# A change to a kernel

A Trainium2 kernel in raw Bass. Each change is traced through the code before it is run; then its result is given, and at the end why.

## The inputs

From the reference program:

~~~python
kernel_name = 'mk_decoder_postln_d1_seqx_r4_b80d73'
~~~

The reference program's inputs, by name, type and shape:

~~~text
x: float32 [2, 1024, 256]
ctx_1024: float32 [2, 64, 256]
mask_BxS2_ik0: int32 [2, 64]
L0_attn_qkv_w: float32 [768, 256]
L0_attn_qkv_b: float32 [768]
L0_attn_out_w: float32 [256, 256]
L0_attn_out_b: float32 [256]
L0_xattn_Wq: float32 [256, 256]
L0_xattn_Wk: float32 [256, 256]
L0_xattn_Wv: float32 [256, 256]
L0_xattn_Wo: float32 [256, 256]
L0_ffn_router_w: float32 [256, 16]
L0_ffn_router_b: float32 [16]
L0_ffn_w1: float32 [16, 256, 512]
L0_ffn_b1: float32 [16, 512]
L0_ffn_w2: float32 [16, 512, 256]
L0_ffn_b2: float32 [16, 256]
~~~

## The kernel

This version passes the check below. Parts that the changes do not touch are left out, as marked.

~~~python
from contextlib import ExitStack
import concourse.bass as bass
from concourse import mybir
from concourse.alu_op_type import AluOpType as ALU
F32 = mybir.dt.float32
F32R = mybir.dt.float32r
I32 = mybir.dt.int32
U32 = mybir.dt.uint32
ACT = mybir.ActivationFunctionType
AX = mybir.AxisListType
ds = bass.ds
P = 128
B, S, D = 2, 1024, 256
KD = D // P
NT = B * S // P
TPB = S // P
HEADS, DK, SK = 16, 16, 64
HPC = P // DK
HALF = P // 2
HPT = HPC // 2
PAIRS = HEADS // 2
# ... lines 22 to 24 left out
E, K, I = 16, 4, 512
KI = I // P
CAP = B * S
SLOT = 256
# ... lines 29 to 31 left out
HOME = D + E
TOKENS = B * S
LEAST = (TOKENS * K) // SLOT
PAIRS_LEAST = LEAST // 2
PAIRS_MOST = (LEAST + E) // 2
# ... lines 37 to 43 stand in the diff
PAD = 8 - K
KEEP_OK, BV_OK, AL_OK, WVO_OK, VO_OK, TURNED_OK, KT_OK, SETUP_DVE = 2, 4, 5, 6, 8, 15, 17, 18
RAMP = 4
UNROLLED = 8
BIAS = 2
# ... lines 49 to 52 left out
def done(t):
    return t + 1 + BIAS
def tile_of(k):
    return 1 - k if isinstance(k, int) and k < 2 else k
def is_causal(t):
    return isinstance(t, int) and B <= t < 2 * B
def freed(t):
    return t + 1
# ... lines 61 to 68 left out
def pipeline(eng, n, stages, ramp=None, ramp_steps=0, ending=None, unrolled=0, written=0, drain=True):
    depth = max(skew for skew, _ in stages)
    first = max(depth + depth % 2 + 2, unrolled)
    pairs = (n - first - written) // 2
    def static(t):
        for skew, fn in ramp if t < ramp_steps else ending if ending and t > n else stages:
            if 0 <= t - skew < n:
                fn(t - skew, (t - skew) % 2, (t - skew) // 2)
    for t in range(first):
        static(t)
    if pairs > 0:
        with eng.Fori(first // 2, first // 2 + pairs) as i:
            for q in range(2):
                for skew, fn in stages:
                    par = (q - skew) % 2
                    half = (q - skew - par) // 2
                    fn(i * 2 + (q - skew), par, i + half)
    for t in range(first + 2 * max(pairs, 0), n + depth if drain else n + 1):
        static(t)
# ... lines 88 to 105 left out
def decoder_layer(nc, x, ctx, mask, qkv_w, qkv_b, out_w, out_b, wq, wk, wv, wo,
# ... lines 107 to 113 left out
    with ExitStack() as stack:
# ... lines 115 to 117 left out
        def count(name):
            s = sem(name)
            names.append(s)
            return s
        def sb(name, shape, dt=F32, where=stack):
            return where.enter_context(nc.sbuf_tensor(name, shape, dt))
        ps = stack.enter_context(nc.psum_tensor("ps", [P, 8, 512], F32))
# ... lines 125 to 136 left out
        mv = sb("mv", [P, 2, 2])
        ve = sb("ve", [P, 2])
# ... lines 139 to 157 left out
        def sbe(name, shape, dt=F32):
            return sb(name, shape, dt, early)
# ... lines 160 to 162 left out
        blk = sbe("blk", [P, HPC])
        mask_i = sbe("mask_i", [P, B, SK], I32)
        keep = sbe("keep", [P, B, SK])
        hide = sbe("hide", [P, B, SK])
        hide_r = sbe("hide_r", [P, B, KD * HPT, SK], F32R)
# ... lines 168 to 181 left out
        kb = sbe("kb", [P, B * KD, HPT, SK])
        vb = sbe("vb", [P, B, PAIRS, PAIR])
        heads_on = sbe("heads_on", [P, PAIR])
        prob = sbe("prob", [P, 2, S])
        nmax = sbe("nmax", [P, 2])
# ... lines 187 to 193 stand in the diff
        lmax = sbe("lmax", [P, 2])
        lexp = sbe("lexp", [P, 2, E])
        top = sbe("top", [P, 2, K])
        mx8 = sbe("mx8", [P, 2, 8 - K + 8])
        at8 = sbe("at8", [P, 2, 8])
# ... lines 199 to 205 left out
        n_qkv = sbs("n_qkv", [P, 3 * KD, D])
# ... lines 207 to 213 left out
        cT2 = sbs("cT2", [P, KD, B, 2, SK])
# ... lines 215 to 286 left out
        ld_out = sem("ld_out"); ld_qk = sem("ld_qk"); ld_v = sem("ld_v"); ld_wx = sem("ld_wx"); ld_c = sem("ld_c"); ld_zero = sem("ld_zero"); ld_b2 = sem("ld_b2"); ld_r = sem("ld_r")
        c_pool = sem("c_pool"); c_dve = sem("c_dve"); c_pe = sem("c_pe"); c_act = sem("c_act")
        passed = sem("passed")
        low_ok = sem("low_ok"); c_mm = sem("c_mm"); ident_0 = sem("ident_0"); ident_ok = sem("ident_ok"); mask_ok = sem("mask_ok"); kv_ok = sem("kv_ok"); z_ok = sem("z_ok")
        xT_ps = sem("xT_ps"); v_ps = sem("v_ps")
        vh = sem("vh"); vl = sem("vl"); xres = sem("xres"); xTh = sem("xTh"); xTl = sem("xTl")
        q_ps = count("q_ps"); qh = count("qh"); ql = count("ql"); s_ps = count("s_ps")
        mx = count("mx"); mxs = count("mxs"); ex = count("ex"); tp = count("tp"); pth = count("pth"); ptl = count("ptl")
        o_ps = count("o_ps"); ri = count("ri"); res = count("res"); bns = count("bns"); bna = count("bna")
# ... lines 296 to 302 stand in the diff
        x1a = count("x1a"); x1u = count("x1u"); lgb = count("lgb"); lmx = count("lmx")
        lex = count("lex"); l8 = count("l8"); lrest = count("lrest")
        lmk = count("lmk"); lws = count("lws"); lwi = count("lwi")
        pos_ps = count("pos_ps"); lcar = count("lcar"); lpm = count("lpm"); lat = count("lat")
        lidx = count("lidx")
# ... lines 308 to 310 left out
        f_w2 = [sem("f_w20"), sem("f_w21")]; lsh = count("lsh")
        w1h = count("w1h"); w1l = count("w1l"); w2h = count("w2h"); w2l = count("w2l")
        gt = count("gt"); gth = count("gth"); gtl = count("gtl"); hps = count("hps"); gel = count("gel")
        hh = count("hh"); hl = count("hl"); yps = count("yps"); yok = count("yok")
        st_y = [[sem(f"st_y{p}{c}") for c in range(2)] for p in range(2)]
        gel_part = sem("gel_part"); hh_part = sem("hh_part"); hl_part = sem("hl_part"); yok_part = sem("yok_part")
        hm = count("hm"); hmon = count("hmon"); hmrow = count("hmrow")
# ... lines 318 to 332 left out
        def store_tiles(q, half, src, a, size):
            q.dma_start(half[a * P:(a + size) * P, :].rearrange("(a p) d -> p a d", p=P), src[:, a:a + size, 0:D]).then_inc(ld_sum, 16)
        b1e = shT[0:EARLY_STEPS].rearrange("p a c -> p (a c)")
        block = stack.enter_context(nc.Block())
# ... lines 337 to 346 stand in the diff
            for n, w in enumerate((wq, wk, wv, wo)):
                sp.dma_start(n_x[:, n], w.rearrange("(k p) c -> p k c", p=P)).then_inc(ld_wx, 16)
            sp.dma_start(n_ctx[:], ctx.rearrange("b s d -> (b s) d")).then_inc(ld_wx, 16)
            sp.dma_start(rb[:], router_b.rearrange("(o e) -> o e", o=1).broadcast_to([P, E])).then_inc(ld_r, 16)
            for kc in range(KD):
                sp.dma_start(rw[:, kc], router_w[kc * P:(kc + 1) * P, :]).then_inc(ld_r, 16)
            for s in names:
                sp.sem_inc(s, BIAS)
            for s in (w1h, w1l, w2h, w2l, gtl, hh, hl, hmon):
                sp.sem_inc(s, EARLY_STEPS)
# ... lines 357 to 359 left out
            with sp.Fori(0, E * CAP // (4 * SLOT)) as i:
                sp.dma_start(xg_dram[ds(i * (4 * SLOT), 4 * SLOT), :].rearrange("(g p c) d -> p g c d", g=4, p=P),
                             zeros[:].unsqueeze(1).broadcast_to([P, 4, SLOT // P, RW])).then_inc(ld_zero, 16)
# ... lines 363 to 444 left out
        @block.gpsimd
        def _(pool):
            pool.memset(ident[:], 0.0).then_inc(ident_0, 1)
            pool.wait_ge(ident_0, 1)
# ... lines 449 to 455 stand in the diff
            pool.iota(thr_i[:], [[SLOT, CAP // SLOT]], base=1, channel_multiplier=0).then_inc(c_pool, 1)
            pool.iota(even_i[:], [[2, PAIRS_MOST]], base=0, channel_multiplier=0).then_inc(c_pool, 1)
            pool.iota(sid_i[:], [[1, 1]], base=-EARLY_STEPS, channel_multiplier=1).then_inc(c_pool, 1)
            pool.iota(sid1_i[:], [[1, EARLY_STEPS]], base=0, channel_multiplier=0).then_inc(c_pool, 1)
            pool.iota(column_i[:], [[1, P]], base=0, channel_multiplier=0).then_inc(c_pool, 1)
            pool.iota(tile0_i[:], [[P, NT]], base=0, channel_multiplier=0).then_inc(c_pool, 1)
            pool.memset(x_all[:, :, D:RW], 0.0).then_inc(c_pool, 1)
            pool.iota(home_i[:], [[P, NT]], base=0, channel_multiplier=1).then_inc(c_pool, 1)
# ... lines 464 to 466 left out
            pool.wait_ge(c_pool, 14)
            pool.affine_select(tri[:], tri[:], [[1, P]], ALU.is_gt, 0.0, base=0, channel_multiplier=-1).then_inc(c_pool, 1)
            pool.affine_select(blk[:], blk[:], [[-DK, HPC]], ALU.is_ge, 0.0, base=0, channel_multiplier=1).then_inc(c_pool, 1)
            pool.affine_select(trie[:], trie[:], [[1, E], [-1, E]], ALU.is_ge, 0.0, base=0, channel_multiplier=0).then_inc(c_pool, 1)
            pool.wait_ge(c_pool, 17)
            pool.affine_select(blk[:], blk[:], [[DK, HPC]], ALU.is_ge, 0.0, base=DK - 1, channel_multiplier=-1).then_inc(c_pool, 1)
            pool.tensor_copy(iota16[:], iota16i[:]).then_inc(c_pool, 1)
            pool.tensor_copy(thr[:], thr_i[:]).then_inc(c_pool, 1)
            pool.tensor_copy(even[:], even_i[:]).then_inc(c_pool, 1)
            pool.tensor_copy(sid[:], sid_i[:]).then_inc(c_pool, 1)
            pool.tensor_copy(sid1[:], sid1_i[:]).then_inc(c_pool, 1)
            pool.tensor_copy(column[:], column_i[:]).then_inc(c_pool, 1)
            pool.tensor_copy(tile0[:], tile0_i[:]).then_inc(c_pool, 1)
            pool.tensor_copy(x_all[:, :, HOME], home_i[:]).then_inc(c_pool, 1)
            pool.wait_ge(c_pool, 26)
            pool.tensor_scalar(taken[:, 1, 1], iota16[:], float(CAP), 1.0, ALU.mult, ALU.add).then_inc(c_pool, 1)
            pool.memset(zeros[:], 0.0).then_inc(c_pool, 1)
            pool.iota(spare_i[:], [[1, SLOT // P]], base=TOKENS, channel_multiplier=SLOT // P).then_inc(c_pool, 1)
            pool.memset(b2s[:], 0.0).then_inc(c_pool, 1)
            pool.wait_ge(c_pool, 30)
# ... lines 487 to 492 left out
            pool.tensor_scalar(hide[:], keep[:], -1.0, -HIDDEN / HALF, ALU.add, ALU.mult).then_inc(mask_ok, 1)
# ... lines 494 to 496 left out
            for b in range(B):
                pool.tensor_copy(hide_r[:, b], hide[:, b].unsqueeze(1).broadcast_to([P, KD * HPT, SK])).then_inc(mask_ok, 1)
            pool.wait_ge(c_dve, VO_OK)
            for t in range(NT // 2):
                pool.wait_ge(xT_ps, t + 1)
                pool.tensor_tensor(x_all[:, 2 * t:2 * t + 2, 0:D], x_all[:, 2 * t:2 * t + 2, 0:D], vo[:].unsqueeze(1).broadcast_to([P, 2, D]), ALU.add).then_inc(xres, 1)
            pool.wait_ge(c_dve, SETUP_DVE)
            kv = 0
            def kv_step(ins, kv):
                ins.then_inc(kv_ok, 1)
                pool.wait_ge(kv_ok, kv + 1)
                return kv + 1
            for b in range(B):
                for hc in range(KD):
                    for r in range(2):
                        rows = slice(r * HALF, (r + 1) * HALF)
                        kv = kv_step(pool.tensor_tensor(kb[rows, b * KD + hc], kt[rows, hc, b * SK:(b + 1) * SK].unsqueeze(1).broadcast_to([HALF, HPT, SK]),
                                                        blk[rows, r * HPT:(r + 1) * HPT].unsqueeze(2).broadcast_to([HALF, HPT, SK]), ALU.mult), kv)
                for a in range(2):
                    rows = slice(a * SK, (a + 1) * SK)
                    kv = kv_step(pool.tensor_copy(vb[rows, b, :, a * DK:(a + 1) * DK],
                                                  v_sb[rows, b].rearrange("p (g h d) -> p g h d", h=2, d=DK)[:, :, a]), kv)
# ... lines 519 to 524 stand in the diff
            def causal(t, p, k):
                if is_causal(t):
                    pool.wait_ge(first_ok, t - B + 1)
# ... lines 528 to 533 stand in the diff
                pool.indirect_dma_start(
                    out=xg_dram, out_offset=bass.IndirectOffsetOnAxis(ap=idx[:, t, r:r + 1], axis=0),
                    in_=x_all[:, p * TPB + tile_of(k)], in_offset=None).then_inc(sc_early if t < EARLY_TILES else sc_late, 16)
            def ready(t):
                pool.wait_ge(lidx, done(t))
                pool.wait_ge(lsh, done(t))
                pool.wait_ge(x2, done(t))
                pool.sem_inc(passed, 1)
# ... lines 542 to 566 left out
            def results(t, p, k):
# ... lines 568 to 574 left out
                pool.sem_inc(passed, 1)
                early = isinstance(t, int) and t < EARLY_STEPS
                for c in range(2):
                    pool.indirect_dma_start(
                        out=sums[p], out_offset=bass.IndirectOffsetOnAxis(ap=home_row1[:, t, c:c + 1] if early else home_row[:, p, c:c + 1], axis=0),
                        in_=yb1[:, t, c] if early else yb[:, p, c], in_offset=None, compute_op=ALU.add).then_inc(st_y[p][c], 16)
            def no_results(t, p, k):
                pass
            def results_halved(t, p, k):
# ... lines 584 to 586 left out
                for c in range(2):
# ... lines 588 to 591 left out
                    pool.sem_inc(passed, 1)
                    pool.indirect_dma_start(
                        out=sums[p], out_offset=bass.IndirectOffsetOnAxis(ap=home_row[:, p, c:c + 1], axis=0),
                        in_=yb[:, p, c], in_offset=None, compute_op=ALU.add).then_inc(st_y[p][c], 16)
# ... lines 596 to 598 left out
            for m in range(NT // 2):
# ... lines 600 to 602 left out
                pool.tensor_tensor(trstd[:, m % 2], tve[:, m % 2], mhalf[:].broadcast_to([P, 2]), ALU.pow).then_inc(erst, 1)
        @block.tensor
        def _(pe):
# ... lines 606 to 619 left out
            def values(t):
# ... lines 621 to 624 left out
                for a in range(2):
                    rows = slice((2 * t + a) * P, (2 * t + a + 1) * P)
# ... lines 627 to 635 left out
            def turn_context():
# ... lines 637 to 639 left out
                pe.wait_ge(c_pool, 1)
# ... lines 641 to 666 left out
            pe.wait_ge(ld_qk, 16)
            for kc in range(KD):
                for ko in range(KD):
                    mm = pe.matmul(ps[:, 6, kc * D:(kc + 1) * D], n_qkv[:, ko, kc * P:(kc + 1) * P],
                                   n_qkv[:, KD + ko], start=ko == 0, stop=ko == KD - 1)
# ... lines 672 to 675 left out
            for kc in range(KD):
                for ko in range(KD):
                    mm = pe.matmul(ps[:, 7, kc * D:(kc + 1) * D], n_qkv[:, 2 * KD + ko, kc * P:(kc + 1) * P],
# ... lines 679 to 684 left out
            for kc in range(KD):
                for ko in range(KD):
                    mm = pe.matmul(ps[:, 4, D + kc:D + kc + 1], n_qkv[:, KD + ko, kc * P:(kc + 1) * P],
# ... lines 688 to 736 left out
            pe.wait_ge(c_pool, POOL_SETUP)
            def turn_p(t, p, k):
                pe.wait_ge(ex, done(t))
                pe.wait_ge(ptl, freed(t) + 1)
                for kt in range(TPB):
                    mm = pe.transpose(ps[:, 4 + kt // 4, (kt % 4) * P:(kt % 4 + 1) * P],
                                      prob[:, p, kt * P:(kt + 1) * P], ident[:])
                mm.then_inc(tp, 1)
            def attend(t, p, k):
                pe.wait_ge(ptl, done(t))
                pe.wait_ge(pth, done(t))
                pe.wait_ge(x1c, freed(t))
# ... lines 749 to 756 left out
                pe.wait_ge(res, done(upto(t, 1)))
                for kc in range(KD):
                    mm = pe.transpose(ps[:, 7, D + kc * P:D + (kc + 1) * P], xs[:, p, kc * P:(kc + 1) * P], ident[:])
                mm.then_inc(t1, 1)
            def cquery(t, p, k):
# ... lines 762 to 767 stand in the diff
                bank = query_bank(t)
                for oc in range(KD):
                    for ic in range(KD):
                        mm = pe.matmul(ps[:, bank, oc * P:(oc + 1) * P], wqT[:, ic, oc * P:(oc + 1) * P],
                                       x1T[:, ic, ds(p * S + tile_of(k) * P, P)], start=ic == 0, stop=ic == KD - 1)
                mm.then_inc(cq_ps, 1)
            def cscores(t, p, k):
                if not (isinstance(t, int) and t < 2):
                    cscores_of(t, p, k)
            def cscores_of(t, p, k):
                pe.wait_ge(cqc, done(t))
# ... lines 779 to 785 stand in the diff
                for hc in range(KD):
                    for r in range(2):
                        rows = slice(r * HALF, (r + 1) * HALF)
                        mm = pe.matmul(ps[:, r, hc * D:(hc + 1) * D], cq[rows, p, hc], kb[rows, p * KD + hc].rearrange("p h k -> p (h k)"),
                                       start=False, stop=hc == KD - 1)
                mm.then_inc(cs_ps, 1)
            def cturn_p(t, p, k):
                pe.wait_ge(cex, done(t))
                pe.wait_ge(cpc, freed(t) + 1)
                for pair in range(PAIRS):
                    g = SCORED.index(pair)
                    mm = pe.transpose(ps[:, 2 + pair // PPC, (pair % PPC) * P:(pair % PPC + 1) * P],
                                      prob[:, p, g * P:(g + 1) * P], ident[:])
                    if pair == PPC - 1:
                        mm.then_inc(ctpa, 1)
                mm.then_inc(ctp, 1)
# ... lines 802 to 808 left out
            def cattend_first(t, p, k):
                pe.wait_ge(cpca, done(t))
                pe.wait_ge(co, freed(t) + 1)
                attended(0, p)
            def cattend_rest(t, p, k):
                pe.wait_ge(cpc, done(t))
                attended(1, p).then_inc(co_ps, 1)
# ... lines 816 to 820 left out
            def bias_sums(half):
                pe.wait_ge(sh_act, 2)
                for a in range(2):
                    for i in range(4):
                        rows = slice(2 * E * i, 2 * E * (i + 1))
# ... lines 826 to 828 left out
            def project(t, p, k):
                pe.wait_ge(co, done(t))
                if isinstance(t, int) and t == 0:
                    pe.wait_ge(x1c, done(NT - 1))
# ... lines 833 to 840 left out
            def positions(t, p, k):
# ... lines 842 to 855 left out
                    turn_x1(t, p, k)
                if isinstance(t, int) and t == NT - 3:
                    cquery_of(1, 1, 0)
                    cscores_of(0, 0, 0)
# ... lines 860 to 867 stand in the diff
                    pe.wait_ge(b1c, 1)
                else:
                    pe.wait_ge(gth, done(t - 1))
                for c in range(2):
                    for kc in range(KD):
                        mm = pe.transpose(ps[:, 4, kc * SLOT + c * P:kc * SLOT + (c + 1) * P],
                                          xg[:, p, c, kc * P:(kc + 1) * P], ident[:])
                mm.then_inc(gt, 1)
            def up_early(t, p, k, half):
                if half == 0:
# ... lines 878 to 884 stand in the diff
                        pe.wait_ge(gel, done(t - 2))
                for j in range(half * KI // 2, (half + 1) * KI // 2):
                    for kc in range(KD):
                        mm = pe.matmul(ps[:, 2 * p + half, (j % 2) * SLOT:(j % 2 + 1) * SLOT], w1f[:, p, kc, j * P:(j + 1) * P], gT1[:, p, kc],
# ... lines 889 to 922 left out
            at(cturn_p, NT - 1)
            at(turn_early, 0)
            at(up_early, 0, 0)
            at(positions, NT - 3)
            at(project, NT - 2)
            at(cattend_first, NT - 1)
            at(turn_early, 1)
            at(cattend_rest, NT - 1)
            at(up_early, 0, 1)
            at(up_early, 1, 0)
            at(positions, NT - 2)
            at(project, NT - 1)
# ... lines 935 to 937 left out
            at(positions, NT - 1)
# ... lines 939 to 1025 left out
        def _(act):
# ... lines 1027 to 1029 left out
            act.dma_start(bo[:], out_b.rearrange("(o d) -> o d", o=1).broadcast_to([P, D])).then_inc(ld_c, 16)
            act.dma_start(mask_i[:].rearrange("p b k -> p (b k)"),
                          mask.rearrange("b k -> (b k)").rearrange("(o n) -> o n", o=1).broadcast_to([P, B * SK])).then_inc(ld_c, 16)
# ... lines 1033 to 1047 left out
            def q_high_of(t, p, k):
                act.wait_ge(q_ps, done(k))
                act.wait_ge(s_ps, freed(t) + 1)
                for jc in range(KD):
                    ins = act.activation(q_h[:, jc].rearrange("p a c -> p (a c)"), ps[:, 6, jc * 2 * P:(jc + 1) * 2 * P], ACT.Identity,
                                         bias=u[:, jc:jc + 1])
                ins.then_inc(qh, 1)
# ... lines 1055 to 1072 left out
            def exps(t, p, k):
# ... lines 1074 to 1077 left out
                act.activation(prob[:, p], ps[:, score_bank(t, p):score_bank(t, p) + 2].rearrange("p b c -> p (b c)"), ACT.Exp,
                               bias=nmaxs[:, p:p + 1], scale=1.0 / 16.0, accum_out=rsum[:, p:p + 1]).then_inc(ex, 1)
            def x1_turned(t, p, k):
                act.wait_ge(t1, done(t))
                act.activation(x1T[:, :, ds(t * P, P)], ps[:, 7, D:2 * D].rearrange("p (k c) -> p k c", c=P),
                               ACT.Copy).then_inc(x1c, 1)
# ... lines 1084 to 1092 left out
            def p_out(t, p, k):
                act.wait_ge(ctpa, done(t))
                act.wait_ge(co_ps, freed(t) + 1)
                act.activation(cpT[:, 0:PAIRS // 2].rearrange("p k c -> p (k c)"), ps[:, 2], ACT.Copy).then_inc(cpca, 1)
                act.wait_ge(ctp, done(t))
                act.activation(cpT[:, PAIRS // 2:PAIRS].rearrange("p k c -> p (k c)"), ps[:, 3], ACT.Copy).then_inc(cpc, 1)
            def cexps(t, p, k):
# ... lines 1100 to 1107 stand in the diff
            def neg_max(t, p, k):
                act.wait_ge(l8, done(t))
                act.activation(lmax[:, p:p + 1], mx8[:, p, PAD:PAD + 1], ACT.Copy, scale=-1.0).then_inc(lmx, 1)
            def pack_shares(half):
                act.wait_ge(lsh, done(half * (NT // 2) + NT // 2 - 1))
                for a in range(2):
                    ins = act.activation(shares[:, half, a].rearrange("p (b j e) -> p b j e", b=B, e=2 * E),
                                         x_all[:].rearrange("p (b h j a) c -> p b h j a c", b=B, h=2, a=2)[:, :, half, :, a, D:RW], ACT.Copy)
                ins.then_inc(sh_in, 1)
# ... lines 1117 to 1119 left out
            def rexps(t, p, k):
                act.wait_ge(lmx, done(t))
                act.wait_ge(lsh, freed(t))
                act.activation(lexp[:, p], lg[:, p, 0:E], ACT.Exp, bias=lmax[:, p:p + 1]).then_inc(lex, 1)
            def top_sum(t, p, k):
                act.wait_ge(lwi, freed(t))
                act.activation(top[:, p], mx8[:, p, PAD:PAD + K], ACT.Exp, bias=lmax[:, p:p + 1], accum_out=wsum[:, p:p + 1]).then_inc(lws, 1)
# ... lines 1127 to 1137 left out
            pipeline(act, NT, [(2, p_high), (4, last_x1_turned), (0, q_high), (1, last_exps)])
            pipeline(act, NT, [(4, neg_max), (4, rexps), (4, top_sum), (2, p_out), (1, cexps), (2, x1_again), (0, q_out)],
                     ramp=[(4, neg_max), (4, rexps), (4, top_sum), (2, p_out), (0, q_out), (1, cexps), (2, x1_again)], ramp_steps=RAMP,
                     unrolled=UNROLLED, drain=False)
# ... lines 1142 to 1145 left out
            def gelus_early(t, p, k):
                act.wait_ge(hps, done(t))
                act.wait_ge(yps, freed(t))
                for j in range(KI):
                    ins = act.activation(hf[:, p, j], ps[:, 2 * p + j // 2, (j % 2) * SLOT:(j % 2 + 1) * SLOT],
                                         ACT.Gelu, bias=b1s1[:, j, t:t + 1])
                ins.then_inc(gel, 1)
            def y_early(t, p, k):
# ... lines 1154 to 1156 left out
                for c in range(2):
                    ins = act.activation(yb1[:, t, c], ps[:, 5, c * D:(c + 1) * D], ACT.Copy, scale=home1[:, t, c, ds(expert, 1)])
                ins.then_inc(yok, 1)
# ... lines 1160 to 1190 left out
            def y_out(t, p, k):
# ... lines 1192 to 1197 left out
                act.sem_inc(passed, 1)
                for c in range(2):
                    ins = act.activation(yb[:, p, c], ps[:, 6 + p, c * D:(c + 1) * D], ACT.Copy, scale=home_on[:, p, c, ds(expert, 1)])
                ins.then_inc(yok, 1)
            def y_out_halved(t, p, k):
# ... lines 1203 to 1207 left out
                act.sem_inc(passed, 1)
                for c in range(2):
                    act.activation(yb[:, p, c], ps[:, 6 + p, c * D:(c + 1) * D], ACT.Copy,
                                   scale=home_on[:, p, c, ds(expert, 1)]).then_inc(yok_part if c == 0 else yok, 1)
# ... lines 1212 to 1221 left out
            def gelus(t, p, k):
# ... lines 1223 to 1227 left out
                for j in range(KI):
                    ins = act.activation(hf[:, p, j], ps[:, 2 + 2 * p + j // 2, (j % 2) * SLOT:(j % 2 + 1) * SLOT],
                                         ACT.Gelu, bias=b1s[:, j, ds(t, 1)])
                ins.then_inc(gel, 1)
# ... lines 1232 to 1235 left out
            def gelus_halved(t, p, k):
# ... lines 1237 to 1240 left out
                for half in range(2):
                    js = slice(half * KI // 2, (half + 1) * KI // 2)
                    for j in range(js.start, js.stop):
                        ins = act.activation(hf[:, p, j], ps[:, 2 + 2 * p + j // 2, (j % 2) * SLOT:(j % 2 + 1) * SLOT],
                                             ACT.Gelu, bias=b1s[:, j, ds(t, 1)])
                    ins.then_inc(gel_part, 1)
# ... lines 1247 to 1250 left out
            def y_split(t, p, k):
# ... lines 1252 to 1254 left out
                for c in range(2):
                    act.activation(y_h[:, c], ps[:, 6 + p, c * D:(c + 1) * D], ACT.Copy, scale=home_on[:, p, c, ds(expert, 1)]).then_inc(yhh, 1)
# ... lines 1257 to 1261 left out
            for m in range(NT // 2):
                act.wait_ge(shift_ok, m + 1)
                for a in range(2):
                    act.activation(ot[:, 2 * m + a], ps[:, m, a * D:(a + 1) * D], ACT.Identity,
                                   bias=shift[:, m % 2, a:a + 1], scale=trstd[:, m % 2, a:a + 1]).then_inc(eo, 1)
        @block.vector
        def _(dve):
            n = [0]
            def step(ins):
                n[0] += 1
                ins.then_inc(c_dve, 1)
            def low(o, src, hi):
                step(dve.tensor_tensor(o, src, f(hi), ALU.subtract))
            flat = "p k c -> p (k c)"
            def x_low(t):
                dve.wait_ge(xTh, t + 1)
                dve.tensor_tensor(xT_l[:, :, t * 2 * P:(t + 1) * 2 * P], ps[:, t % 2].rearrange("p (k c) -> p k c", k=KD),
                                  f(xT_h[:, :, t * 2 * P:(t + 1) * 2 * P]), ALU.subtract).then_inc(xTl, 1)
            def v_low(t):
                dve.wait_ge(vh, t + 1)
                dve.tensor_tensor(v_l[:, 2 * t:2 * t + 2].rearrange("p a d -> p (a d)"), ps[:, 2 + t % 2],
                                  f(v_h[:, 2 * t:2 * t + 2].rearrange("p a d -> p (a d)")), ALU.subtract).then_inc(vl, 1)
# ... lines 1284 to 1288 left out
            for kc in range(KD):
                step(dve.tensor_copy(bvr[:, kc], bv[:, kc:kc + 1].broadcast_to([P, P])))
# ... lines 1291 to 1301 left out
            step(dve.tensor_tensor(vo[:], ps[:, 4, 0:D], bo[:], ALU.add))
# ... lines 1303 to 1306 left out
            def row_max_of(t, p, k):
                dve.wait_ge(s_ps, done(t))
                dve.wait_ge(ex, freed(t))
                dve.tensor_reduce(nmax[:, p:p + 1], ps[:, score_bank(t, p):score_bank(t, p) + 2].rearrange("p b c -> p (b c)"), AX.X, ALU.max).then_inc(mx, 1)
# ... lines 1311 to 1315 left out
            def q_low_of(t, p, k):
                dve.wait_ge(qh, done(k))
                dve.wait_ge(s_ps, freed(t) + 1)
                for jc in range(KD):
                    ins = dve.scalar_tensor_tensor(q_l[:, jc].rearrange("p a c -> p (a c)"), ps[:, 6, jc * 2 * P:(jc + 1) * 2 * P], u[:, jc:jc + 1],
                                                   f(q_h[:, jc].rearrange("p a c -> p (a c)")), ALU.add, ALU.subtract)
                ins.then_inc(ql, 1)
            for t in range(NT // 2):
# ... lines 1324 to 1332 left out
                if t == 3:
                    dve.wait_ge(c_pe, 6)
                    step(dve.tensor_copy(cT[:].rearrange(flat), ps[:, 4, 0:D]))
                    for a in range(2):
                        step(dve.tensor_copy(cT2[:, :, :, a], ps[:, 4, 0:D].rearrange("p (k b s) -> p k b s", b=B, s=SK)))
                    dve.wait_ge(ident_ok, 1 + KD)
                    for kc in range(KD):
                        step(dve.scalar_tensor_tensor(router_of(kc), ps[:, 4, D:D + E], -1.0 / D, rw[:, kc], ALU.mult, ALU.add))
                    assert n[0] == TURNED_OK, n[0]
                if t == 4:
                    dve.wait_ge(c_mm, 4)
                    step(dve.tensor_tensor(kt[:].rearrange("p k (b s) -> p k b s", s=SK), ps[:, 5, 0:D].rearrange("p (k b s) -> p k b s", b=B, s=SK),
                                           keep[:].unsqueeze(1).broadcast_to([P, KD, B, SK]), ALU.mult))
# ... lines 1346 to 1353 left out
            def p_low(t, p, k):
                dve.wait_ge(pth, done(t))
                dve.wait_ge(o_ps, freed(t) + 1)
                dve.tensor_tensor(pT_l[:].rearrange(flat), ps[:, 4:6].rearrange("p b c -> p (b c)"), f(pT_h[:].rearrange(flat)),
                                  ALU.subtract).then_inc(ptl, 1)
            def finish(t, p, k):
# ... lines 1360 to 1362 left out
                dve.wait_ge(o_ps, done(t))
                dve.scalar_tensor_tensor(yres[:, p], ps[:, 7, 0:D], rinv[:, p:p + 1],
                                         x_all[:, ds(t, 1), 0:D].rearrange("p a d -> p (a d)"), ALU.mult, ALU.add).then_inc(res, 1)
                dve.wait_ge(res, done(t))
                dve.bn_stats(bn[:, p], yres[:, p]).then_inc(bns, 1)
# ... lines 1368 to 1375 stand in the diff
                dve.tensor_scalar(xs[:, p], yres[:, p], mv[:, p, 0:1], rstd[:, p:p + 1], ALU.subtract, ALU.mult).then_inc(x1, 1)
            heads = "p (h k) -> p h k"
            def scored(t, p):
                if is_causal(t):
                    return prob[:, p].rearrange(heads, k=SK)
                return ps[:, 0:2].rearrange("p b (h k) -> p (b h) k", k=SK)
            def first_scores(t, p, k):
                if is_causal(t):
                    dve.wait_ge(cs_ps, done(t))
                    dve.wait_ge(ctp, freed(t))
                    dve.tensor_copy(prob[:, p], ps[:, 0:2].rearrange("p b c -> p (b c)")).then_inc(first_ok, 1)
            def head_max(t, p, k):
                if not (isinstance(t, int) and t == 0):
                    head_max_of(t, p, k)
            def head_max_of(t, p, k):
                if is_causal(t):
# ... lines 1392 to 1412 stand in the diff
                    norm1(t, p, k)
            pipeline(dve, NT, [(3, last_finish), (2, p_low), (3, early_norm1), (1, row_max), (0, q_low)])
            def head_inv(t, p, k):
                dve.wait_ge(co_ps, done(t))
# ... lines 1417 to 1421 left out
            def stats2(t, p, k):
                dve.wait_ge(cy, done(t))
                dve.bn_stats(bn[:, p], summed).then_inc(cbns, 1)
            def aggr2(t, p, k):
# ... lines 1426 to 1434 stand in the diff
                                  ALU.subtract, ALU.mult).then_inc(x2, 1)
            def logits_out(t, p, k):
                dve.wait_ge(crst, done(t))
                dve.wait_ge(lex, freed(t))
                dve.scalar_tensor_tensor(lg[:, p, 0:E], ps[:, 7, P:P + E], rstd[:, p:p + 1], rb[:], ALU.mult, ALU.add).then_inc(lgb, 1)
            def largest(t, p, k):
                dve.wait_ge(lgb, done(t))
                dve.wait_ge(lws, freed(t))
                dve.sem_inc(passed, 1)
                dve.max(mx8[:, p, PAD:PAD + 8], lg[:, p, 0:E]).then_inc(l8, 1)
            def without_top(t, p, k):
                dve.wait_ge(l8, done(t))
                dve.sem_inc(passed, 1)
# ... lines 1448 to 1452 left out
            def share_sum(t, p, k):
                dve.wait_ge(lws, done(t))
                dve.reciprocal(winv[:, p:p + 1], wsum[:, p:p + 1]).then_inc(lwi, 1)
            def all_shares(t, p, k):
# ... lines 1457 to 1460 left out
            def rows_of(t, p, k):
                dve.wait_ge(pos_ps, done(t))
                dve.wait_ge(lcar, freed(t) + 1)
                dve.tensor_tensor(taken[:, p], ps[:, 6, D:D + 2 * E].rearrange("p (a e) -> p a e", e=E),
                                  taken[:, 1 - p, 1].unsqueeze(1).broadcast_to([P, 2, E]), ALU.add).then_inc(lcar, 1)
            def chosen_rows(t, p, k):
                dve.wait_ge(lcar, done(t))
                dve.tensor_tensor(posm[:, p], taken[:, p, 0], f(mk[:, p]), ALU.mult).then_inc(lpm, 1)
            def slots(t, p, k):
                dve.wait_ge(lpm, done(t))
                dve.sem_inc(passed, 1)
                dve.max(at8[:, p], posm[:, p]).then_inc(lat, 1)
            def indices(t, p, k):
                dve.wait_ge(lat, done(t))
                dve.tensor_scalar(idx[:, ds(t, 1), :].rearrange("p a r -> p (a r)"), at8[:, p, 0:K], -1.0, None, ALU.add).then_inc(lidx, 1)
# ... lines 1476 to 1486 stand in the diff
                m[0] += 1
                ins.then_inc(tb_dve, 1)
                dve.wait_ge(tb_dve, m[0])
            def table_early(t, p, k):
                if isinstance(t, int) and t == EARLY_TILES - 1:
                    tstep(dve.scalar_tensor_tensor(cnt[:], iota16[:], -float(CAP), taken[:, p, 1], ALU.mult, ALU.add))
                    tstep(dve.scalar_tensor_tensor(cmp8[:], cnt[:].unsqueeze(2).broadcast_to([P, E, NB]), -float(SLOT - 1),
                                                   thr[:].unsqueeze(1).broadcast_to([P, E, NB]), ALU.add, ALU.is_gt))
                    tstep(dve.tensor_reduce(full[:], cmp8[:], AX.X, ALU.add))
                    tstep(dve.tensor_tensor(cmpe[:], trie[:], full[:].unsqueeze(1).broadcast_to([P, E, E]), ALU.mult))
                    tstep(dve.tensor_reduce(ends1[:], cmpe[:], AX.X, ALU.add))
                if isinstance(t, int) and t == EARLY_TILES:
                    tstep(dve.tensor_tensor(past1[:], ends1[0:1].unsqueeze(1).broadcast_to([1, EARLY_STEPS, E]),
                                            sid1[:].unsqueeze(2).broadcast_to([1, EARLY_STEPS, E]), ALU.is_le))
                    tstep(dve.tensor_reduce(es1[:], past1[:], AX.X, ALU.add))
                    tstep(dve.tensor_tensor(past1[:], past1[:], full[0:1].unsqueeze(1).broadcast_to([1, EARLY_STEPS, E]), ALU.mult))
                    tstep(dve.tensor_reduce(st1[:], past1[:], AX.X, ALU.add))
                    tstep(dve.tensor_tensor(st1[:], sid1[:], st1[:], ALU.subtract))
                    tstep(dve.tensor_scalar(st1[:], st1[:], float(SLOT), None, ALU.mult))
                    tstep(dve.tensor_copy(tab1[:, EARLY_STEPS:2 * EARLY_STEPS], es1[:]))
                    dve.scalar_tensor_tensor(tab1[:, 0:EARLY_STEPS], es1[:], float(CAP), st1[:], ALU.mult, ALU.add).then_inc(tb1, 1)
                if isinstance(t, int) and t == EARLY_TILES + 1:
                    tstep(dve.tensor_tensor(kept[:], full[:], ends1[:], ALU.subtract))
                    tstep(dve.tensor_scalar(kept[:], kept[:], float(EARLY_STEPS), 0.0, ALU.add, ALU.max))
# ... lines 1511 to 1514 left out
                dve.tensor_copy(home1[:, t], xg[:, p, :, D:HOME + 1]).then_inc(hm, 1)
            def early_homes(t, p, k):
                if t == NT - 3:
                    at(early_home, 0)
# ... lines 1519 to 1525 stand in the diff
            tstep(dve.tensor_tensor(cmp8[:], cnt[:].unsqueeze(2).broadcast_to([P, E, NB]),
                                    thr[:].unsqueeze(1).broadcast_to([P, E, NB]), ALU.is_gt))
            tstep(dve.tensor_reduce(ntile[:], cmp8[:], AX.X, ALU.add))
            tstep(dve.tensor_tensor(ntile[:], ntile[:], kept[:], ALU.subtract))
            tstep(dve.tensor_tensor(cmpe[:], trie[:], ntile[:].unsqueeze(1).broadcast_to([P, E, E]), ALU.mult))
            tstep(dve.tensor_reduce(ends[:], cmpe[:], AX.X, ALU.add))
            tstep(dve.tensor_scalar(past[:], ends[0:NSTEP], sid[:], None, ALU.is_le))
            tstep(dve.tensor_reduce(es[:], past[:], AX.X, ALU.add))
            tstep(dve.tensor_tensor(past2[:], past[:], ntile[0:NSTEP], ALU.mult))
            tstep(dve.tensor_reduce(st[:], past2[:], AX.X, ALU.add))
            tstep(dve.tensor_scalar(stepe[:], iota16[0:NSTEP], es[:], None, ALU.is_equal))
            tstep(dve.tensor_tensor(shift1[:], stepe[:], kept[0:NSTEP], ALU.mult))
            tstep(dve.tensor_reduce(row[:], shift1[:], AX.X, ALU.add))
            tstep(dve.tensor_tensor(row[:], row[:], st[:], ALU.subtract))
            tstep(dve.tensor_scalar(row[:], row[:], sid[:], float(SLOT), ALU.add, ALU.mult))
            tstep(dve.scalar_tensor_tensor(row[:], es[:], float(CAP), row[:], ALU.mult, ALU.add))
# ... lines 1542 to 1544 left out
            tstep(dve.tensor_reduce(npf[:], begun[:], AX.X, ALU.add))
            tstep(dve.tensor_scalar(more_pairs[:], npf[0:1], float(EARLY_STEPS // 2 - PAIRS_LEAST), None, ALU.add))
# ... lines 1547 to 1555 left out
            def split_up(t, p, k):
# ... lines 1557 to 1560 left out
                dve.tensor_tensor(w1_l[:, p], w1f[:, p], f(w1_h[:, p]), ALU.subtract).then_inc(w1l, 1)
            def w2_low(t, p, k):
                dve.wait_ge(w2h, done(t))
                dve.wait_ge(yps, freed(t))
                dve.tensor_tensor(w2_l[:, p], w2f[:, p], f(w2_h[:, p]), ALU.subtract).then_inc(w2l, 1)
# ... lines 1566 to 1574 left out
            def g_low(t, p, k):
                dve.wait_ge(gth, done(t))
                dve.wait_ge(hps, freed(t))
                dve.tensor_tensor(gT_l[:, p].rearrange(flat), ps[:, p], f(gT_h[:, p].rearrange(flat)), ALU.subtract).then_inc(gtl, 1)
            def h_low(t, p, k):
                dve.wait_ge(hh, done(t))
                dve.wait_ge(yps, freed(t))
                dve.tensor_tensor(h_l[:, p], hf[:, p], f(h_h[:, p]), ALU.subtract).then_inc(hl, 1)
            def h_low_halved(t, p, k):
                dve.wait_ge(yps, freed(t))
                for half in range(2):
                    js = slice(half * KI // 2, (half + 1) * KI // 2)
                    dve.wait_ge(hh_part, half + 1)
                    dve.tensor_tensor(h_l[:, p, js], hf[:, p, js], f(h_h[:, p, js]), ALU.subtract).then_inc(hl_part, 1)
# ... lines 1589 to 1594 left out
            def choose(t, p, k):
                dve.wait_ge(hmon, done(t))
                for c in range(2):
                    dve.tensor_scalar(away[:, c], tile0[:], -1.0, home_on[:, p, c, E:E + 1], ALU.mult, ALU.add).then_inc(tb_dve, 1)
                dve.wait_ge(tb_dve, TABLE_STEPS + 2)
                for c in range(2):
                    dve.tensor_tensor(chosen[:, c], column[:].unsqueeze(1).broadcast_to([P, NT, P]),
                                      away[:, c].unsqueeze(2).broadcast_to([P, NT, P]), ALU.is_equal).then_inc(tb_dve, 1)
                expert = dve.value_load(tab[1:2, ds(t, 1)], min_val=0, max_val=E - 1)
                dve.wait_ge(yhh, 2)
                for c in range(2):
                    dve.scalar_tensor_tensor(y_l[:, c], ps[:, 6 + p, c * D:(c + 1) * D], home_on[:, p, c, ds(expert, 1)], f(y_h[:, c]),
                                             ALU.mult, ALU.subtract).then_inc(yll, 1)
# ... lines 1608 to 1616 left out
            for m in range(NT // 2):
                dve.wait_ge(eb, 1 + m // 2 % 2)
                dve.wait_ge(odd_in[m // 2], 16)
                dve.tensor_tensor(ps[:, m], ps[:, m], total2[:, 2 * m:2 * m + 2].rearrange("p a d -> p (a d)"), ALU.add).then_inc(odd_ok, 1)
            for m in range(NT // 2):
# ... lines 1622 to 1634 left out
                dve.tensor_scalar(tve[:, m % 2], tmv[:, m % 2, :, 1], EPS, None, ALU.add).then_inc(evar, 1)
# ... lines 1636 to 1653 left out
~~~

## The check

Each version is built for the chip and then run in the instruction-level simulator with its race detector on. The run must end, and the outputs must be finite and agree with the reference within bounds. A version can fail by a data race, a semaphore race, a deadlock, NaN or inf, wrong values, a read of memory that it has not written, or a refusal by the build. The simulator fills memory that was never written with NaN and refuses most reads of bytes that still belong to an earlier tile.

## Change 1, to the kernel above

~~~diff
--- before.py
+++ after.py
@@ -37,7 +37,8 @@
 NSTEP = 2 * PAIRS_MOST
 EPS = 1e-5
 NEG = -10000.0
-HIDDEN = NEG * 4.0
+SCORE = 0.25
+HIDDEN = NEG
 POOL_SETUP = 30
 TABLE_STEPS = 36
 LOWEST, TAKEN = -3.0e38, -2.0e38
@@ -187,7 +188,7 @@
         nmaxs = sbe("nmaxs", [P, 2])
         rsum = sbe("rsum", [P, 2])
         rinv = sbe("rinv", [P, 2])
-        hmax = sbe("hmax", [P, 2, HEADS])
+        hneg = sbe("hneg", [P, 2, HEADS])
         hinv = sbe("hinv", [P, KD, P])
         lg = sbe("lg", [P, 2, E + 8 - K])
         rest = sbe("rest", [P, 2, E + 8 - K])
@@ -296,7 +297,7 @@
         var = count("var"); rst = count("rst"); x1 = count("x1")
         t1 = count("t1"); x1c = count("x1c")
         cq_ps = count("cq_ps"); cqc = count("cqc"); cs_ps = count("cs_ps"); first_ok = sem("first_ok"); causal_ok = sem("causal_ok")
-        cmx = count("cmx"); csub = count("csub"); cex = count("cex"); ctp = count("ctp"); ctpa = count("ctpa"); cpca = count("cpca"); cpc = count("cpc"); co_ps = count("co_ps")
+        cmx = count("cmx"); cex = count("cex"); ctp = count("ctp"); ctpa = count("ctpa"); cpca = count("cpca"); cpc = count("cpc"); co_ps = count("co_ps")
         cinv = count("cinv"); co = count("co");
         cy = count("cy"); cbns = count("cbns"); cbna = count("cbna")
         cvar = count("cvar"); crst = count("crst"); x2 = count("x2")
@@ -337,10 +338,10 @@
         @block.sync
         def _(sp):
             sp.dma_start(n_out[:], out_w.rearrange("(k p) c -> p k c", p=P)).then_inc(ld_out, 16)
-            sp.dma_start(n_qkv[:, 0:2 * KD], qkv_w[0:2 * D].rearrange("(k p) c -> p k c", p=P)).then_inc(ld_qk, 16)
             def load_x(t):
                 sp.dma_start(x_all[:, 2 * t:2 * t + 2, 0:D], x_rows[t * 2 * P:(t + 1) * 2 * P, :].rearrange("(a p) d -> p a d", p=P)).then_inc(pair_in[t], 16)
             load_x(0)
+            sp.dma_start(n_qkv[:, 0:2 * KD], qkv_w[0:2 * D].rearrange("(k p) c -> p k c", p=P)).then_inc(ld_qk, 16)
             sp.dma_start(n_qkv[:, 2 * KD:3 * KD], qkv_w[2 * D:3 * D].rearrange("(k p) c -> p k c", p=P)).then_inc(ld_v, 16)
             for t in range(1, NT // 2):
                 load_x(t)
@@ -449,7 +450,7 @@
             pool.affine_select(ident[:], ident[:], [[-1, P]], ALU.not_equal, 1.0, base=0, channel_multiplier=1).then_inc(ident_ok, 1)
             pool.memset(ones[:], 1.0).then_inc(c_pool, 1)
             pool.memset(tri[:], 1.0).then_inc(c_pool, 1)
-            pool.memset(blk[:], 1.0).then_inc(c_pool, 1)
+            pool.memset(blk[:], SCORE).then_inc(c_pool, 1)
             pool.memset(mhalf[:], -0.5).then_inc(c_pool, 1)
             pool.memset(trie[:], 1.0).then_inc(c_pool, 1)
             pool.iota(iota16i[:], [[1, E]], base=0, channel_multiplier=0).then_inc(c_pool, 1)
@@ -519,6 +520,9 @@
                     if b == 0:
                         kv = kv_step(pool.memset(heads_on[rows, a * DK:(a + 1) * DK], 1.0), kv)
             def root(t, p, k):
+                pool.wait_ge(bna, done(t))
+                pool.sem_inc(passed, 1)
+                pool.tensor_scalar(ve[:, p:p + 1], mv[:, p, 1:2], EPS, None, ALU.add).then_inc(var, 1)
                 pool.wait_ge(var, done(t))
                 pool.tensor_tensor(rstd[:, p:p + 1], ve[:, p:p + 1], mhalf[:], ALU.pow).then_inc(rst, 1)
             pipeline(pool, NT, [(0, root)])
@@ -528,6 +532,8 @@
                     pool.affine_select(prob[:, p].rearrange("p (h k) -> p h k", k=SK), prob[:, p].rearrange("p (h k) -> p h k", k=SK),
                                        [[0, HEADS], [-1, SK]], ALU.is_ge, HIDDEN, base=0, channel_multiplier=1).then_inc(causal_ok, 1)
             def root2(t, p, k):
+                pool.wait_ge(cbna, done(t))
+                pool.tensor_scalar(ve[:, p:p + 1], mv[:, p, 1:2], EPS, None, ALU.add).then_inc(cvar, 1)
                 pool.wait_ge(cvar, done(t))
                 pool.tensor_tensor(rstd[:, p:p + 1], ve[:, p:p + 1], mhalf[:], ALU.pow).then_inc(crst, 1)
             def send(t, p, k, r):
@@ -762,6 +768,7 @@
                 if not (isinstance(t, int) and t < 2):
                     cquery_of(t, p, k)
                 if isinstance(t, int) and t == 2:
+                    pe.wait_ge(x1c, done(NT - 2))
                     turn_x1(NT - 1, (NT - 1) % 2, (NT - 1) // 2)
             def cquery_of(t, p, k):
                 pe.wait_ge(cqc, freed(t) + 1)
@@ -779,7 +786,7 @@
                 if isinstance(t, int) and is_causal(t - 1):
                     pe.wait_ge(first_ok, t - B)
                 else:
-                    pe.wait_ge(csub, freed(t) + 1)
+                    pe.wait_ge(cex, freed(t) + 1)
                 for r in range(2):
                     rows = slice(r * HALF, (r + 1) * HALF)
                     pe.matmul(ps[:, r], ones_r[rows], hide_r[rows, p].rearrange("p h k -> p (h k)"), start=True, stop=False)
@@ -860,8 +867,8 @@
             pipeline(pe, NT, [(2, turn_p), (4, last_turn_x1), (1, last_scores), (0, query), (2, attend)],
                      ramp=[(1, scores), (2, turn_p), (4, last_turn_x1), (0, query), (2, attend)], ramp_steps=3)
             pe.wait_ge(ld_b2, 16 * 4)
-            pipeline(pe, NT, [(1, cscores), (2, cturn_p), (4, positions), (3, project), (2, cattend_first),
-                              (0, cquery), (2, cattend_rest)], unrolled=UNROLLED, drain=False)
+            pipeline(pe, NT, [(1, cscores), (2, cturn_p), (0, cquery), (4, positions), (2, cattend_first),
+                              (3, project), (2, cattend_rest)], unrolled=UNROLLED, drain=False)
             def turn_early(t, p, k):
                 pe.wait_ge(f_x[p], 16 * k + 16)
                 if t == 0:
@@ -878,7 +885,7 @@
                     pe.wait_ge(gth, done(t))
                     pe.wait_ge(f_w1[p], 16 * k + 16)
                     if t == 0:
-                        pe.wait_ge(csub, done(NT - 1))
+                        pe.wait_ge(cex, done(NT - 1))
                     elif t == 1:
                         pe.wait_ge(cpc, done(NT - 1))
                     else:
@@ -1100,8 +1107,14 @@
                 if not (isinstance(t, int) and t == 0):
                     cexps_of(t, p, k)
             def cexps_of(t, p, k):
-                act.wait_ge(csub, done(t))
-                act.activation(prob[:, p], prob[:, p], ACT.Exp, scale=0.25).then_inc(cex, 1)
+                act.wait_ge(cmx, done(t))
+                if not is_causal(t):
+                    act.wait_ge(ctp, freed(t))
+                for h in range(HEADS):
+                    own = slice(h * SK, (h + 1) * SK)
+                    ins = act.activation(prob[:, p, own], prob[:, p, own] if is_causal(t) else ps[:, h * SK // 512, h * SK % 512:h * SK % 512 + SK], ACT.Exp,
+                                         bias=hneg[:, p, h:h + 1])
+                ins.then_inc(cex, 1)
             def x1_again(t, p, k):
                 act.wait_ge(x1u, freed(t))
                 act.activation(x1q[:, p], x1T[:, :, ds(p * S + tile_of(k) * P, P)], ACT.Copy).then_inc(x1a, 1)
@@ -1368,8 +1381,6 @@
                 dve.wait_ge(bns, done(t))
                 dve.sem_inc(passed, 1)
                 dve.bn_aggr(mv[:, p], bn[:, p]).then_inc(bna, 1)
-                dve.wait_ge(bna, done(t))
-                dve.tensor_scalar(ve[:, p:p + 1], mv[:, p, 1:2], EPS, None, ALU.add).then_inc(var, 1)
             def norm1(t, p, k):
                 dve.wait_ge(rst, done(t))
                 dve.wait_ge(t1, freed(t))
@@ -1392,21 +1403,13 @@
                     dve.wait_ge(causal_ok, t - B + 1)
                 else:
                     dve.wait_ge(cs_ps, done(t))
-                dve.tensor_reduce(hmax[:, p], scored(t, p), AX.X, ALU.max).then_inc(cmx, 1)
-            def sub_max(t, p, k):
+                dve.tensor_reduce(hneg[:, p], scored(t, p), AX.X, ALU.max, negate=True).then_inc(cmx, 1)
+            def late_norm1(t, p, k):
                 if isinstance(t, int) and t == 1:
                     norm1(NT - 1, (NT - 1) % 2, (NT - 1) // 2)
-                if not (isinstance(t, int) and t == 0):
-                    sub_max_of(t, p, k)
-            def sub_max_of(t, p, k):
-                dve.wait_ge(cmx, done(t))
-                dve.wait_ge(ctp, freed(t))
-                dve.tensor_tensor(prob[:, p].rearrange(heads, k=SK), scored(t, p),
-                                  hmax[:, p].unsqueeze(2).broadcast_to([P, HEADS, SK]), ALU.subtract).then_inc(csub, 1)
             def last_finish(t, p, k):
                 if isinstance(t, int) and t == NT - 1:
                     head_max_of(0, 0, 0)
-                    sub_max_of(0, 0, 0)
                 finish(t, p, k)
             def early_norm1(t, p, k):
                 if not (isinstance(t, int) and t == NT - 1):
@@ -1426,9 +1429,6 @@
                 dve.wait_ge(cbns, done(t))
                 dve.sem_inc(passed, 1)
                 dve.bn_aggr(mv[:, p], bn[:, p]).then_inc(cbna, 1)
-            def var2(t, p, k):
-                dve.wait_ge(cbna, done(t))
-                dve.tensor_scalar(ve[:, p:p + 1], mv[:, p, 1:2], EPS, None, ALU.add).then_inc(cvar, 1)
             def norm2(t, p, k):
                 dve.wait_ge(crst, done(t))
                 dve.tensor_scalar(halves(x_all[:, ds(p * TPB + tile_of(k), 1), 0:D].rearrange("p a d -> p (a d)")), summed, mv[:, p, 0:1], rstd[:, p:p + 1],
@@ -1476,11 +1476,11 @@
             dve.wait_ge(ld_r, 16 * 3)
             dve.wait_ge(low_ok, 2)
             order = [(3, head_inv), (4, logits_out), (3, head_norm), (4, largest), (4, norm2), (4, without_top), (4, chosen_mask),
-                     (1, head_max), (1, sub_max), (4, rows_of), (3, stats2), (4, chosen_rows),
-                     (3, aggr2), (4, slots), (3, var2), (4, indices), (4, share_sum), (4, all_shares)]
+                     (1, head_max), (4, rows_of), (3, stats2), (4, chosen_rows),
+                     (3, aggr2), (4, slots), (4, indices), (4, share_sum), (4, all_shares)]
             ramp = [(3, head_inv), (4, logits_out), (3, head_norm), (1, first_scores), (4, largest), (4, norm2), (4, without_top), (4, chosen_mask),
-                    (1, head_max), (1, sub_max), (4, rows_of), (3, stats2), (4, chosen_rows),
-                    (3, aggr2), (4, slots), (3, var2), (4, indices), (4, share_sum), (4, all_shares)]
+                    (1, head_max), (1, late_norm1), (4, rows_of), (3, stats2), (4, chosen_rows),
+                    (3, aggr2), (4, slots), (4, indices), (4, share_sum), (4, all_shares)]
             m = [0]
             NB = CAP // SLOT
             def tstep(ins):
@@ -1519,7 +1519,7 @@
                     at(early_home, 1)
             ending = [(3, head_inv), (3, head_norm), (4, logits_out), (4, largest), (4, norm2), (4, without_top), (4, chosen_mask),
                       (4, rows_of), (4, chosen_rows), (4, share_sum), (4, slots), (4, all_shares), (4, indices),
-                      (3, stats2), (3, aggr2), (3, var2), (4, early_homes)]
+                      (3, stats2), (3, aggr2), (4, early_homes)]
             pipeline(dve, NT, order + [(4, table_early)], ramp=ramp, ramp_steps=2 * B + 1, ending=ending, unrolled=UNROLLED, written=ROUNDED_OUT)
             dve.wait_ge(lcar, done(NT - 1))
             tstep(dve.scalar_tensor_tensor(cnt[:], iota16[:], -float(CAP), taken[:, (NT - 1) % 2, 1], ALU.mult, ALU.add))
~~~

### Trace

1. Hunks in order.
   - Constants: `SCORE = 0.25`, `HIDDEN` goes from -40000 to -10000.
   - `hmax` becomes `hneg`, same shape. Semaphore `csub` is dropped.
   - Sync queue: `load_x(0)` moves ahead of the q/k weight load (`pair_in[0]`, `ld_qk`).
   - `blk` is filled with 0.25.
   - GpSimd `root` and `root2` now write `ve` from `mv`, after waits on `bna` and `cbna`.
   - TensorE: `x1c` wait at `cquery(2)`; `csub` waits become `cex`; `cquery` moves before `positions`, `project` and `cattend_first`.
   - ScalarE `cexps_of`: sixteen activations from PSUM banks 0 and 1 (or `prob`), bias `hneg`.
   - VectorE: variance steps and `sub_max` removed, `head_max` negates, `late_norm1` added, lists adjusted.

2. Scale. `kb` is `kt` times `blk`, so products carry 0.25. The two `affine_select` calls on `blk` only replace entries with 0.0. Masked entries: `hide` = (0-1)*(10000/64) = -156.25, summed over 64 rows of `ones_r`, gives -10000. Formerly -40000 was scaled by 0.25 in the exp. The causal fill is -10000, formerly -40000 scaled likewise. 156.25 has few significant bits, so the F32R copy loses nothing. `Exp` now runs with scale 1 and bias -max, the same function.

3. Operands. `hneg[:, p, h:h + 1]` is a [P,1] bias, which the Trainium skill's ScalarE page allows. For h=7 the source is bank 0, columns 448:512; for h=8 it is bank 1, columns 0:64; for h=15 bank 1, 448:512. No slice crosses a bank. The GpSimd `tensor_scalar` touches `mv` and `ve`, both SBUF. `negate=True` is a new keyword on `tensor_reduce`; the printed lines do not define it, and its name and use agree on a negated maximum.

4. Do banks 0 and 1 get rewritten while ScalarE reads them? `cscores_of(t)` waits `cex` >= `freed(t) + 1` = t+2, which is `done(t-1)` = t-1+1+2. For t=5 that is 7, the value after `cexps(4)`, the previous reader. Behind the causal tiles the wait is on `first_ok`: t=3 needs 1, t=4 needs 2. There the only reader of PSUM was `first_scores`, because `cexps_of(2)` and `cexps_of(3)` read `prob`. t=2 waits for `cex` 4, so `cexps(1)`. `head_max(t)` also reads the banks, but `cexps_of` waits `cmx`, so it precedes `cex`; the two readers never share the bank at once. At the tail `up_early` at t=0 writes banks 0 and 1 and waits `cex, done(NT - 1)`. Closed.

5. Can `head_max(t)` overwrite `hneg[:, p]` while `cexps(t-2)` still reads it on ScalarE? Formerly producer and consumer of `hmax` were both on VectorE, so this is a new cross-engine hazard. Away from causal tiles, `cs_ps(t)` follows `cex(t-1)`, and ScalarE is FIFO. For t=4, `cscores` has `first_ok` 2 in place of the `cex` wait, and `first_ok` 2 by itself says nothing about `cexps(2)`. But `head_max(4)` runs at VectorE step 5, and `head_inv(2)` stands first in that step with `dve.wait_ge(co_ps, done(t))`. `co_ps(2)` follows `cpc(2)`, `ctp(2)`, and `cturn_p(2)` with `pe.wait_ge(cex, done(t))`. So `cexps(2)` has finished. t=5 closes by `cex(4)`, and also by `head_inv(3)`.

6. `prob` writes moved from VectorE to ScalarE. For plain tiles `act.wait_ge(ctp, freed(t))` gives t+1 = `done(t-2)`: the last reader of that half is done. For t=2,3 the wait is skipped, but `first_scores` waits the same `ctp`, then `first_ok`, `causal_ok`, `cmx` lead to ScalarE. For t=0 and t=1 the bias satisfies `ctp`, so the self-attention reader `turn_p(NT-2)` or `turn_p(NT-1)` must be ordered otherwise. The site that calls `cexps_of(0)` is left out. For t=1, ScalarE's first pipeline is over, with `p_high` consuming the transposes. For t=0, `cmx(0)` comes from `head_max_of(0)` inside `last_finish(NT-1)` at VectorE step NT+2, after `p_low(NT-2)` at step NT with its `pth` wait; `pth` comes from the conversion of those transposes. So `cmx` itself carries the order.

7. Does ScalarE waiting `cmx(0)` where it waited `csub(0)` make a cycle? `csub(0)` was produced right after `cmx(0)` at the same place, so the new wait is met no later. In the middle, at TensorE step s, `cscores(s-1)` needs `cexps(s-2)` of ScalarE step s-1. That needs `head_max(s-2)` of VectorE step s-1, which needs `cs_ps(s-2)`, issued first in TensorE step s-1, and `head_inv(s-4)`, whose `co_ps` is from TensorE step s-2. ScalarE's earlier `p_out(s-3)` needs `cturn_p(s-3)`, also before anything that could wait back. No cycle in the printed lines.

8. `ve`, `mv`, `rstd`. `root(t)` waits `bna`, writes `ve[p]`, waits `var`, then runs the pow. Its completion wait covers the GpSimd rule that consecutive instructions are no barrier. Can `bn_aggr(t)` overwrite `mv[p]` while GpSimd reads t-2? `norm1(t-2)` ran earlier on VectorE with `dve.wait_ge(rst, done(t))`, and `rst` follows `var`. `norm1(NT-1)` runs at step 2, before `aggr2(1)` at step 4 reuses half 1. In the second phase `norm2(t-1)` at step t+3 precedes `aggr2(t)`, with its `crst` wait. `norm1` and `norm2` read `mv` without their own `bna` wait, but `rst`/`crst` imply it.

9. `late_norm1` stands only in `ramp`. It acts at t=1 with skew 1, step 2, and ramp covers steps 0 to 4. So it runs exactly once. `norm1(NT-1)` needs `rst(NT-1)`, from `bna(NT-1)` in the first VectorE pipeline.

10. `cquery` moved forward: does `cquery(3)` read `x1T` before `project(0)` has waited for `x1c`? At step 3 it now precedes `project(0)`. t=3 has p=1, k=1, `tile_of(1)` = 0, so tile 8. The added `pe.wait_ge(x1c, done(NT - 2))` at step 2 covers tiles up to 14. `cquery_of(2)`, ahead of that wait, reads tile 0, covered by `attend`'s `x1c` >= `freed(t)`. Tile 15 is read at t=15, after `project(0)` waited `done(NT - 1)`.

11. Can the step-2 wait hang? `turn_x1(NT-1)` needs `norm1(NT-1)`, which VectorE runs after `head_max(1)`; its `cs_ps(1)` was issued first in the same TensorE step. `cattend_first(0)` is now behind it, but nothing VectorE does up to step 2 needs `co_ps`. `query_bank` and the rest of `turn_x1` are left out. `cquery_of` still waits for the preceding query's evacuation through `cqc`.

12. The moved load keeps its own semaphores: `load_x(0)` fills `pair_in[0]`, the weights `ld_qk`. `load_x` is defined before use. `var2` and `sub_max` vanish from all three lists and from their calls.

13. Weighing. The riskiest new access is `hneg` rewritten at t=4, closed by `head_inv`'s `co_ps` wait; next the early query reads of `x1T`, closed by the added `x1c` wait. What remains is the unseen bank of the queries and the `negate` keyword. No fault was found; the forecast is a pass.

Verdict before the run: it passes the check (chance of passing: 85 in 100).

### Result

The version passed the check. It also gave the right result on a Trainium2 chip.

## Why change 1 passed

A near version failed with a data race:

~~~text
PsumBankConflict: PSUM bank conflict (core 0): PE WRITE(ps) and the earlier Activation READ(ps) both use PSUM bank 7, partitions 0-31, and nothing orders them: the earlier instruction is Activation instruction #108 and engine PE is only synchronized with Activation instructions through #107.
Prior Instruction I-3910 : ACT Activation wait:S[t1]>=17 out=[dt.float32@x1T_set+1792:[[4096, 128], [2048, 2], [1, 128]]] in=[dt.float32@ps_set+3840:[[4096, 128], [1, 256]], 0, 1, 0] func=ActivationFunctionType.Copy  update:S[x1c]++1
[cut]
~~~

From that version to this one:

~~~diff
--- before.py
+++ after.py
@@ -769,4 +769,5 @@
                     cquery_of(t, p, k)
                 if isinstance(t, int) and t == 2:
+                    pe.wait_ge(x1c, done(NT - 2))
                     turn_x1(NT - 1, (NT - 1) % 2, (NT - 1) // 2)
             def cquery_of(t, p, k):
~~~

The fragile place is the second half of PSUM bank 7. `x1_turned` reads `ps[:, 7, D:2 * D]` on ScalarE, and `turn_x1(NT - 1)` rewrites it from inside `cquery` at t=2.

The message's reader waits `t1` >= 17 and writes `x1T` at 1792 = 14*128. It is therefore tile 14, reading `ps` at 3840 = 7*512+256. The PE writer is not printed in the message; it is likely the transpose of `turn_x1(NT - 1)`, directly below the only differing line.

In the earlier passing kernel, `cattend_first(0)` came before `cquery(2)`. Its `pe.wait_ge(cpca, done(t))` waited for `p_out(0)`, which follows the first ScalarE pipeline on that in-order queue. The change issues `cquery` before `cattend_first`, so that order is lost. What remains ahead of it at that step in the printed lines, `cex` of tile 0 and `cqc` of tile 1, is too early: PE was synchronized only through #107 and the read is #108.

`pe.wait_ge(x1c, done(NT - 2))` asks for 14+1+2 = 17, the value that the tile 14 read itself posts. The rule is in the message and in the Trainium skill's PSUM page: two engines on one bank and quadrant must be ordered, and the page says hardware does not arbitrate. The near version on a chip: not run.

The trace in hindsight. The forecast was right. Steps 5, 6 and 8 closed the new cross-engine reuse of `hneg`, `prob` and `mv` correctly, but the bank 7 hazard was never tested.

Step 13 is false: "the early query reads of `x1T`, closed by the added `x1c` wait". `attend(NT - 1)` already waits `x1c` >= 16, covering tiles 0 to 13. Tile 14 is read at t=13, after `project(0)` waited 18. The added wait orders the PSUM write.

Step 12 is false: "vanish from all three lists". `sub_max` stood only in `order` and `ramp`.

Step 11 is false where it says of `cs_ps(1)` that it "was issued first in the same TensorE step": the printed `cscores` does nothing for t below 2, so the scores of tile 1 are issued elsewhere, in lines left out.

Step 3 took `negate` by its name, and step 11 rested on the left-out parts of `turn_x1` and `query_bank`. The pass settles these for the simulator, and the correct chip result agrees.

To carry over. When a stage of an unrolled pipeline is moved earlier on TensorE, list the waits of the stages it now precedes, and check whether each PSUM bank it writes was protected only by one of them.
